# A change to a kernel

A Trainium2 kernel in raw Bass. Each change is traced through the code before it is run; then its result is given, and at the end why.

## The inputs

The reference program's inputs, by name, type and shape:

~~~text
x: float32 [8, 64, 224, 224]
L0_conv_W_id: float32 [64, 64, 3, 3]
L0_conv_b_id: float32 [64]
L0_conv_W_dl: float32 [64, 64]
L0_conv_b_dl: float32 [64]
L0_conv_W_al: float32 [64, 64]
L0_conv_b_al: float32 [64]
L0_conv_W1_low: float32 [4, 64]
L0_conv_W2_low: float32 [64, 4]
L0_conv_W_dh: float32 [192, 192]
L0_conv_b_dh: float32 [192]
L0_conv_W_ah: float32 [192, 192]
L0_conv_b_ah: float32 [192]
L0_conv_W1_high: float32 [12, 192]
L0_conv_W2_high: float32 [192, 12]
L0_conv_W_enc: float32 [64, 256, 3, 3]
L0_conv_b_enc: float32 [64]
~~~

## The kernel

This version passes the check below. Parts that the changes do not touch are left out, as marked.

~~~python
from collections import namedtuple
from contextlib import ExitStack
import numpy as np
import concourse.bass as bass
from concourse import mybir
ALU = mybir.AluOpType
ACT = mybir.ActivationFunctionType
AX = mybir.AxisListType
F32 = mybir.dt.float32
F16 = mybir.dt.float16
B, C, H, W = 8, 64, 224, 224
HW = H * W
G = 32
P = 128
HALF = H // 2
EPS = 1e-5
TAPS = 9
WP = W + 2
R = 8
NB = HALF // R
RH = R + 2
NT = 2 * W
XS = 3
NREC = HALF // 2
# ... lines 25 to 28 left out
LB = B - 1
# ... lines 30 to 32 left out
ER = 8
NE = H // ER
EH = ER + 2
CH = 4
NTILE = W // 4
NI = 6
NODES = [0.0, 0.75, -0.75, 1.5, -1.5]
STEP = 0.75
VW = NI * NTILE
MN = CH * NTILE
EN = ER * W // 2
D_EVEN_AT = 6952
SMALL_AT = 14136
KEPT = HALF - 7 * (1 + 2 + 4)
CG = 8
NGR = C // CG
HR = HALF
# ... lines 50 to 55 stand in the diff
          -0.8037387518059161, 0.49761866763201545, 0.02963552764599851, -0.07576571478927333]
MX = [0, 0, 6, 0, 0, 1, 1, 4, 5, 1, 3, 0, 0, 0, 3, 2]
MY = [0, 1, 0, 5, 2, 0, 2, 0, 0, 6, 0, 4, 6, 3, 5, 2]
NK = len(MX)
NF = 7
SUM_L = float(np.sum(DEC_LO) ** 3)
SUM_H = float(np.sum(DEC_LO) ** 2 * np.sum(DEC_HI))
NG = 2 * NF
# ... lines 64 to 69 left out
    at = np.array([[p ** k for p in NODES] + [1.0 if k == 3 else 0.0] for k in range(4)])
# ... lines 71 to 77 left out
def constants():
# ... lines 79 to 92 left out
    fw = np.zeros((H, 2, NI, NTILE))
    bt = input_transform()
    for t in range(NTILE):
        for j in range(NI):
# ... lines 97 to 105 stand in the diff
    for p in range(P):
        for k, q in enumerate((p ^ 1, p ^ C, p ^ 1 ^ C)):
# ... lines 108 to 116 left out
    inside = np.zeros((6, 3, 2, NTILE), np.float16)
    for ky in range(3):
        for kind in range(3):
# ... lines 120 to 122 left out
            else:
                inside[ky, kind] = -1.0
# ... lines 125 to 131 stand in the diff
        "ident": np.concatenate([np.eye(C), np.eye(C)], axis=0).astype(f),
        "pick": pick.astype(f),
        "dsum": dsum.astype(f),
        "inside": inside.reshape(6, 3 * 2 * NTILE),
# ... lines 136 to 142 stand in the diff
        def sem(stack, name):
            return stack.enter_context(nc.semaphore(name))
        ps = top.enter_context(nc.psum_tensor("ps", [P, 8, 512], F32))
        psum = [ps[:, i, :] for i in range(8)]
        partner = sb(top, "partner", [P, 3, P])
        mv_all = sb(top, "mv_all", [P, LB, 2])
        norm_all = sb(top, "norm_all", [P, B, 2])
        w_max = sb(top, "w_max", [P, 1])
        b_id = sb(top, "b_id", [P, 1])
        big = sb(top, "big", [P, 2 * ROWS])
        early, e_map = big[:, 0:2 * SX], big[:, 2 * SX:2 * ROWS]
        rows = [big[0:HALF, k * ROWS:k * ROWS + ROWS].rearrange("w (r s c) -> w r s c", r=HR, s=2) for k in range(2)]
        pool_of = sb(top, "pool_of", [P, C * W])
        e_max = sb(top, "e_max", [P, 4])
        einv = sb(top, "einv", [P, 1])
# ... lines 158 to 160 left out
        rows_out = [sem(top, f"rows_out{k}") for k in range(2)]
        step_in = [sem(top, f"step_in{k}") for k in range(2)]
        with ExitStack() as mid:
            images, ahead = main(nc, x, t, out, ps, psum, sb, sem, top, pool_of, early, e_map, partner, mv_all, norm_all, w_max, unit)
            shared = [sb(mid, f"shared{k}", [P, NI * 3 * C]) for k in range(2)]
            weff = [m[:, :].bitcast(F16).rearrange("p (s i y e) -> p s i y e", s=2, i=NI, y=3) for m in shared]
            late = 2 * SX + 4608
            u32 = big[:, late:late + 2 * NI * 3 * C].rearrange("p (s i y e) -> p s i y e", s=2, i=NI, y=3)
            late += 2 * NI * 3 * C
            b32, bn = [big[:, late + 4 * C * k:late + 4 * C * (k + 1)] for k in range(2)]
            late += 8 * C
            even = big[:, late:late + 4 * C].rearrange("p (k y e) -> p k y e", k=2, y=2)
# ... lines 173 to 175 left out
            at = [0]
            def carve(lanes, n, dt, pattern, **sizes):
# ... lines 178 to 193 stand in the diff
            assert spot == D_EVEN_AT - 4 * MN and 3 * GS <= spot <= 4 * GS - 7 * C
            ab = carve(P, 4 * MN, F32, "p (k a n) -> p k a n", k=2, a=2)
            d_even = carve(P, 2 * EH * VW, F16, "p (b r s n) -> p b r s n", b=2, r=EH, s=2)
            bw = carve(P, 2 * C, F16, "p (i e) -> p i e", i=4)
            records7 = carve(P, NREC * 6, F32, "p (n k) -> p n k", k=6)
            assert at[0] <= SMALL_AT
            spare = [m[:, TAPS * C:2 * TAPS * C] for m in shared]
# ... lines 201 to 210 left out
            def spread_max(pe):
                pe.wait_ge(emax_part, 5)
                pe.matmul(psum[7][:, 0:P], emx[:, 5:6].broadcast_to((P, P)), partner[:, 0, :], start=True, stop=True).then_inc(emax_all, 1)
            link = Link(cleared, einv_ready, b32_in, act_rows, dve_rows, first_split, emx, emax_part, emax_all, spread_max, sx, stat_in, unit)
            with ExitStack() as pre:
# ... lines 216 to 219 left out
                placed = {"wa_high": spare[1][0:96, 0:6 * C].rearrange("p (g n) -> p g n", g=2),
                          "w2_high": spare[1][0:12, 6 * C:9 * C],
# ... lines 222 to 231 stand in the diff
                    first.sync(sp)
# ... lines 233 to 253 left out
                    images.gpsimd(pool)
# ... lines 255 to 271 stand in the diff
        fh = sb(s1, "fh", [HALF, 2, NS1])
        records = sb(s1, "records", [HALF, C, 2, 6])
        w32 = shared[0][:, 0:TAPS * C].rearrange("p (t e) -> p t e", t=TAPS)
        wmx = sb(s1, "wmx", [P, 2])
        mhalf = sb(s1, "mhalf", [P, 1])
        lane_var = sb(s1, "lane_var", [P, 1])
# ... lines 278 to 283 stand in the diff
        z = sb(s1, "z", [12, 2])
        sg = sb(s1, "sg", [96, 3])
# ... lines 286 to 291 left out
        at = [2 * C]
# ... lines 293 to 308 left out
        w_in = sem(top, "w_in")
# ... lines 310 to 315 stand in the diff
        wmax_part = sem(top, "wmax_part")
# ... lines 317 to 325 left out
        row_ready = sem(top, "row_ready")
        normal = sem(top, "normal")
        dch = sem(top, "dch")
        t_done = sem(top, "t_done")
        s_ready = sem(top, "s_ready")
# ... lines 331 to 338 left out
        rows_first = sem(top, "rows_first")
# ... lines 340 to 361 left out
        FIRST = 24
        after = {"mean": 3, "variance": 9, "project": 15, "weigh": 23, "squeeze": 29, "excite": 33, "bias": 39,
                 "weights0": 45, "weights1": 49, "weights2": 53, "weights3": 57}
        stage_at = {n: s for s, n in after.items()}
        small, low_bank = psum[7], psum[6]
        def sync(sp):
            def load(k):
                wc, g = k // NGR, k % NGR
# ... lines 370 to 373 left out
            def write(k):
                wc, hh = part(k)
                sp.wait_ge(act_rows, scalar_rows(C * k + C))
                sp.wait_ge(dve_rows, vector_rows(C * k + C))
# ... lines 378 to 387 stand in the diff
            for s in range(2):
                sp.dma_start(w32[C * s:C * s + C, :, :], t["w_id"]).then_inc(w_in, 16)
                sp.dma_start(b_id[C * s:C * s + C, :], t["b_id"]).then_inc(w_in, 16)
            sp.dma_start(partner[:, :, :], t["partner"]).then_inc(consts_in, 16)
            for n in names:
                sp.dma_start(c3[n][(slice(None),) * len(t[n].shape)], t[n]).then_inc(consts_in, 16)
            for k in range(NGR, 2 * NGR):
# ... lines 395 to 397 left out
                sp.wait_ge(product, C + CG * g + CG)
                sp.wait_ge(measured, g + 1)
# ... lines 400 to 416 stand in the diff
                                 x[1, :, s * HALF + k * CR // 2:s * HALF + (k + 1) * CR // 2, :].rearrange("c h w -> c (h w)"))                      .then_inc(stat_in[k], 16)
            sp.wait_ge(ends_set, 1)
            for k in range(2):
# ... lines 420 to 433 stand in the diff
                for j in js:
                    for wc in range(2):
                        mm = pe.matmul(low_bank[:, j * NG:j * NG + NG], u_sum[:, wc, 2 * j:2 * j + 2, :].rearrange("w u c -> w (u c)"),
                                       c3["gw"][:, wc, :], start=(wc == 0), stop=(wc == 1))
                return mm
            def mean():
# ... lines 440 to 442 left out
                pe.matmul(small[:, 0:C], ones[:, :], mv[:, :, 0], start=True, stop=True).then_inc(mean_done, 1)
            def variance():
                pe.wait_ge(dev_ready, 1)
                pe.matmul(small[:, C:2 * C], ones[:, :], dev[:, 0, :], start=True, stop=True).then_inc(var_done, 1)
# ... lines 447 to 513 left out
            for k in range(4):
# ... lines 515 to 518 left out
                for c in range(C):
# ... lines 520 to 522 left out
                    elif n == 2 or hh == 0 and c % CG == 0:
                        pe.wait_ge(group_in[g], 32 * wc + 32)
# ... lines 525 to 536 left out
                    far_out = last_rows(psum[bank][0:HALF, :], 0, length)
                    pe.matmul(far_out, xg[g][:, far, c % CG, :], last_rows(fh[:, far, :], first, length),
# ... lines 539 to 545 stand in the diff
        def scalar(act):
# ... lines 547 to 558 left out
            def bias():
# ... lines 560 to 564 left out
                for j, kx, v in ((0, 0, -1.0), (3, 2, -64 / 27)):
                    for n in range(2):
# ... lines 567 to 579 stand in the diff
                        bank, _ = place(n)
                        act.wait_ge(product, n + 1)
                        length = HR + NF if hh == 0 else HR
                        ps = psum[bank][0:HALF, 0:2 * length].rearrange("w (s r) -> w s r", s=2)
# ... lines 584 to 587 left out
                    if k == LAST:
                        if c + 1 == after["excite"]:
                            excite()
# ... lines 591 to 597 stand in the diff
                        if c in (48, 52):
                            split_hi((c - 48) // 4)
            act.wait_ge(b32_in, 32)
        def vector(dve):
            count = [0]
            def step(ins):
                count[0] += 1
                ins.then_inc(dch, 1)
                dve.wait_ge(dch, count[0])
            def spread(pairs):
                return pairs.unsqueeze(2).broadcast_to((P, G, 2))
            def measure(k, c):
                wc, g = k // NGR, k % NGR
                if c == 0:
                    dve.wait_ge(group_in[g], 32 * wc + 32)
# ... lines 613 to 617 left out
            def aggregate(c):
                if c % CG == 0:
                    dve.wait_ge(measured, NGR + c // CG + 1)
                dve.bn_aggr(mv[:, c, :], records[:, c, :, :].rearrange("p a b -> p (a b)")).then_inc(aggregated, 1)
            gm = gmean.rearrange("p g a -> p (g a)")
            def mean():
# ... lines 624 to 629 stand in the diff
                dve.tensor_tensor(dev[:, 0, :], dev[:, 0, :], mv[:, :, 1], ALU.add).then_inc(dev_ready, 1)
                step(dve.tensor_tensor_reduce(masked[:, 0, :], gm, c3["ident"][:, :], -1.0, 0.0, ALU.mult, ALU.add,
                                              neg_m[:, 0:1]))
            def variance():
# ... lines 634 to 636 left out
                dve.tensor_tensor_reduce(masked[:, 1, :], gvar.rearrange("p g a -> p (g a)"), c3["ident"][:, :],
                                         1.0, 0.0, ALU.mult, ALU.add, lane_var[:, 0:1]).then_inc(var_ready, 1)
            def second_project():
# ... lines 640 to 658 left out
                ins.then_inc(s_ready, 1)
# ... lines 660 to 665 left out
            def weigh():
                dve.wait_ge(y_done, 1)
                for g in range(3):
                    m = C if g == 0 else 96
                    step(dve.tensor_tensor_reduce(junk[0:m, g, :], low_bank[0:m, 200 + NK * g:200 + NK * g + NK],
                                                  c3["pick"][0:m, g, :], 1.0, 0.0, ALU.mult, ALU.add,
                                                  yd[0:m, g:g + 1]))
# ... lines 673 to 680 stand in the diff
                dve.tensor_scalar(z[0:12, 1:2], low_bank[0:12, 257:258], 0.0, None, ALU.max).then_inc(z_ready, 1)
            def excite():
                dve.memset(inside[:, :, :, :], 0.0).then_inc(ends_set, 1)
            def bias():
# ... lines 685 to 694 left out
            def weights(k, part):
                sw, n = k // 2, k % 2
# ... lines 697 to 701 left out
                def node(i, w, p):
                    step(dve.scalar_tensor_tensor(u32[:, sw, i, ys, :], g[:, :, 1, :], p, w, ALU.mult, ALU.add))
# ... lines 704 to 710 stand in the diff
                if part == 1:
                    step(dve.scalar_tensor_tensor(q, g[:, :, 2, :], far * far, u32[:, sw, 0, ys, :], ALU.mult, ALU.add))
# ... lines 713 to 725 left out
            step(dve.memset(yd[:, :], 0.0))
# ... lines 727 to 733 stand in the diff
                                      apply_absolute_value=True).then_inc(wmax_part, 1)
# ... lines 735 to 738 left out
                for c in range(C):
                    n = C * k + c
                    if by_vector(n):
                        bank, _ = place(n)
                        dve.wait_ge(product, n + 1)
                        length = HR + NF if hh == 0 else HR
                        ps = psum[bank][0:HALF, 0:2 * length].rearrange("w (s r) -> w s r", s=2)
# ... lines 746 to 770 left out
            dve.reciprocal(einv[:, :], emx[:, 6:7]).then_inc(einv_ready, 1)
        def gpsimd(pool):
            pool.wait_ge(wmax_part, 1)
            pool.partition_all_reduce(wmx[:, 1:2], wmx[:, 0:1], P, bass.bass_isa.ReduceOp.max).then_inc(wmax_all, 1)
# ... lines 775 to 790 stand in the diff
                pool.wait_ge(s_high, 2 + u)
                pool.tensor_tensor(s_hl[u][:, :, :, 1, :].rearrange("w h r e -> w (h r) e"),
                                   s_in[u].rearrange("w h r e -> w (h r) e"),
                                   s_hl[u][:, :, :, 0, :].rearrange("w h r e -> w (h r) e"), ALU.subtract).then_inc(first_split, 1)
# ... lines 795 to 801 stand in the diff
        CHR, CHN = CR // 2, 2 * NCH
# ... lines 803 to 807 left out
        bias_summed = sem(top, "bias_summed")
# ... lines 809 to 819 stand in the diff
        conv_done = sem(top, "conv_done")
# ... lines 821 to 831 left out
        FIRST = EH - 1
        NCK = CHN * LB
        CPS = 8
        NU = 2 * NE
# ... lines 836 to 839 left out
        def fresh(step):
# ... lines 841 to 846 stand in the diff
        def rows_of(u):
            return CH - 1 if u == NU - 1 else CH
# ... lines 849 to 855 left out
        LATE = (ROWS - 2 * SX) // EN
# ... lines 857 to 868 stand in the diff
                if k >= 4:
                    sp.wait_ge(stat_used, k - 3)
                j, c = k // CHN, k % CHN
                for s in range(2):
                    sp.dma_start(sx[k % 4][C * s:C * s + C, :],
                                 x[j + 1, :, s * HALF + c * CHR:s * HALF + c * CHR + CHR, :].rearrange("c h w -> c (h w)"))\
# ... lines 875 to 882 stand in the diff
            sp.wait_ge(dve_rows, 3 * C // 2)
# ... lines 884 to 899 left out
        def tensor(pe):
            def gen(tile, lhs):
                k = tile if tile < FIRST else (tile - FIRST) % ER
                if tile in (0, 1, 1 + CH):
                    pe.wait_ge(first_split, 1 + (tile + CH - 1) // CH)
# ... lines 905 to 907 left out
                if k >= 3:
                    pe.wait_ge(lo_done, tile - 2)
                elif k == 2 and tile >= FIRST + ER:
# ... lines 911 to 929 stand in the diff
                o = o.rearrange("p (r t) -> p r t", t=NTILE)
                column = slice(0, 0) if i in (1, 2) else slice(NTILE - 1, NTILE) if v else slice(0, 1)
# ... lines 932 to 934 left out
                for n, (a, b, kind, cols) in enumerate(parts):
                    m = inside[:, kind:kind + 1, v, cols].broadcast_to((P, b - a, cols.stop - cols.start))
                    mm = pe.matmul(o[:, a:b, cols], bw[:, j, :], m, start=False, stop=(n == len(parts) - 1))
                return mm
            def conv(step, bank, pair):
                n = step % 2
                for place, i in enumerate(pair):
                    o = [psum[bank][C * s:C * s + C, MN * place:MN * place + MN] for s in range(2)]
                    pieces = [(a, b, sw, ky) for a, b in ((0, 0), (0, 1), (1, 0)) for sw in range(2) for ky in range(3)]
# ... lines 944 to 964 left out
            for step in range(NE):
# ... lines 966 to 986 left out
                if fresh(step):
                    pe.wait_ge(lo_done, tile_of(step, 6))
# ... lines 989 to 996 left out
            ahead.conv_rest(pe)
        def scalar(act):
# ... lines 999 to 1005 stand in the diff
                act.copy(s_hl[u % 2][:, :, :, 0, :].rearrange("w h r e -> w (h r) e"),
                         s_in[u % 2].rearrange("w h r e -> w (h r) e")).then_inc(s_high, 1)
            def put(step):
# ... lines 1009 to 1012 left out
                for k in range(4):
                    ins = act.activation(o[:, k, :], z_of(step)[:, k, :], ACT.Identity, scale=e_max[:, k:k + 1], bias=b_id[:, 0:1])
                ins.then_inc(map_done, 1)
# ... lines 1016 to 1022 stand in the diff
# ... lines 1023 to 1027 left out
            def positive(step):
                act.wait_ge(z_done, step + 1)
                act.activation(side_of(step), z_of(step), ACT.Relu, scale=99.0).then_inc(pos_done, 1)
            def copy_second(step):
# ... lines 1032 to 1036 left out
                act.activation(ab[:, 1, :, :], ps[:, 5:7, MN:2 * MN], ACT.Identity, bias=shift[:, 0:1]).then_inc(second_copied, 1)
            def high_weights(g):
                act.activation(of_nodes(weff[0], g), of_nodes(u32, g), ACT.Identity, scale=einv[:, 0:1]).then_inc(weights_high, 1)
# ... lines 1040 to 1064 left out
            for step in range(NE):
# ... lines 1066 to 1068 left out
                for k in range(fresh(step)):
                    hi(tile_of(step, k), m, 2 + k)
                    if step == 0:
# ... lines 1072 to 1081 stand in the diff
                    ahead.normed(act)
                    ahead.high(act, 0)
# ... lines 1084 to 1086 left out
                if step + 1 < NE:
                    act.wait_ge(lo_done, FIRST + ER * step)
                    act.copy(d[m][:, :, 0:2, :, :].rearrange("p a r s w -> p a (r s w)"),
                             d[step % 2][:, :, ER:EH, :, :].rearrange("p a r s w -> p a (r s w)")).then_inc(carried, 1)
# ... lines 1091 to 1098 stand in the diff
                    for k in range(4):
                        act.activation(e_max[:, k:k + 1], emx[:, 6:7], ACT.Copy, scale=0.01 * STEP ** k).then_inc(e_max_set, 1)
# ... lines 1101 to 1109 left out
        def vector(dve):
# ... lines 1111 to 1118 stand in the diff
                    return
# ... lines 1120 to 1124 left out
                if i == 1:
                    ins.then_inc(stat_used, 1)
                    if k % CHN == CHN - 1:
                        dve.wait_ge(stat_used, k + 1)
                        dve.bn_aggr(mv_all[:, k // CHN, :], records[:, :, :].rearrange("p a b -> p (a b)")).then_inc(aggregated, 1)
# ... lines 1130 to 1134 left out
            def outer(step):
# ... lines 1136 to 1139 left out
                dve.tensor_tensor(z[:, 3, :], psum[4][:, MN:2 * MN], z[:, 3, :], ALU.add).then_inc(z_done, 1)
# ... lines 1141 to 1143 left out
            for step in range(NE):
# ... lines 1145 to 1148 left out
                    dve.memset(d[m][:, :, EH - 1, :, :], 0.0).then_inc(pads_set, 1)
# ... lines 1150 to 1156 stand in the diff
                        outer(step - 1)
# ... lines 1158 to 1174 left out
                    now += 1
# ... lines 1176 to 1189 stand in the diff
                pool.tensor_tensor(of_nodes(weff[1], g), of_nodes(u32, g), of_nodes(weff[0], g), ALU.subtract).then_inc(weights_low, 1)
            def split_lo(u):
                pool.wait_ge(s_high, u - 1)
                pool.tensor_tensor(s_hl[u % 2][:, :, :, 1, :].rearrange("w h r e -> w (h r) e"),
                                   s_in[u % 2].rearrange("w h r e -> w (h r) e"),
                                   s_hl[u % 2][:, :, :, 0, :].rearrange("w h r e -> w (h r) e"), ALU.subtract).then_inc(s_split, 1)
            def inner(step):
                pool.wait_ge(ab_done, step + 1)
# ... lines 1198 to 1204 stand in the diff
                pool.tensor_tensor(z[:, 0, :], ab[:, 0, 0, :], ab[:, 0, 1, :], ALU.add)
# ... lines 1206 to 1209 left out
            def both_rows(step):
                pool.wait_ge(map_done, step + 1)
                if step % NB in MINIMAL:
                    rows = e_map[:, step * EN:(step + 1) * EN].rearrange("p (g q w) -> p g q w", g=2, q=2)
                    pool.tensor_tensor(rows[:, :, 1, :], rows[:, :, 1, :], rows[:, :, 0, :], ALU.add).then_inc(map_summed, 1)
            def leaky(step):
# ... lines 1216 to 1229 stand in the diff
            pool.wait_ge(bias_high, 1)
            pool.tensor_tensor(bw[32:38, :, :].rearrange("p i e -> p (i e)"), bn[32:38, :], b16[32:38, :], ALU.subtract).then_inc(bias_ready, 1)
# ... lines 1232 to 1268 left out
        def carve(n):
            late[0] += n
            return tail[:, late[0] - n:late[0]]
# ... lines 1272 to 1288 left out
        sums = pooled(AT_S, 2 * CH * W)
# ... lines 1290 to 1304 left out
        small = [SMALL_AT]
# ... lines 1306 to 1354 left out
        up, dn = slice(0, C), slice(C, P)
# ... lines 1356 to 1550 left out
        def product(pe, i, s, v, rows_of, bank, last):
            for kx in range(3):
                for h, u in ((0, 0), (1, 0), (0, 1)):
                    for r in range(2):
                        lanes = slice(C * r, C * r + C)
                        for k in range(2):
                            mm = pe.matmul(psum[bank + r][C * k:C * k + C, 0:NT], wt[i % 2][lanes, h, s, kx, :],
                                           v[u][lanes, rows_of(k), kx:kx + W], start=False, stop=last and kx == 2 and u == 1, skip_group_check=True)
            return mm
# ... lines 1560 to 1794 left out
        ahead = Ahead(load=load, weights_load=weights_load, dummies=dummies, pads=pads, norms=norms, spread=spread, build=build,
                      normed=lambda act: act.wait_ge(normed, 1), high=high, full=full, split=split, edges=edges, root=root_of, partners=partners,
                      sets=sets, spread_rows=spread_rows, clear=clear, first_seed=first_seed, conv_first=conv_first, conv_rest=conv_rest)
# ... lines 1798 to 1812 left out
        b_id=a["b_id"].reshape(C, 1),
# ... lines 1814 to 1835 left out
~~~

## The check

Each version is built for the chip and then run in the instruction-level simulator with its race detector on. The run must end, and the outputs must be finite and agree with the reference within bounds. A version can fail by a data race, a semaphore race, a deadlock, NaN or inf, wrong values, a read of memory that it has not written, or a refusal by the build. The simulator fills memory that was never written with NaN and refuses most reads of bytes that still belong to an earlier tile. The race detector takes semaphore waits and drains, with what follows from them, as order. Queue order serves between TensorE's matmuls and transposes, except in the row-tile case below; on another engine it does not order a compute instruction's write after an earlier compute instruction's read, whatever the distance. It also counts as data races, when nothing orders them, two engines on one PSUM bank and 32-partition quadrant, reads included; two matmuls from different row tiles of one tiling mode into one bank and quadrant; and two Pool instructions in which different Q7 cores both read or both write the same 16 partitions, the cores being counted from each operand's start partition. A wait on an engine's compute instruction covers its earlier compute instructions. Most reads of SBUF or PSUM bytes last written under another tensor's name are refused, padding included.

## Change 1, to the kernel above

~~~diff
--- before.py
+++ after.py
@@ -50,6 +50,9 @@
 GS = 2 * CG * HALF
 SX = CR * W
 ROWS = HR * P
+BLK = 56
+LANES = 64 + BLK
+HT = NTILE // 2
 DEC_LO = [-0.07576571478927333, -0.02963552764599851, 0.49761866763201545, 0.8037387518059161,
           0.29785779560527736, -0.09921954357684722, -0.012603967262037833, 0.0322231006040427]
 DEC_HI = [-0.0322231006040427, -0.012603967262037833, 0.09921954357684722, 0.29785779560527736,
@@ -97,9 +100,12 @@
             if 0 <= 4 * t - 1 + j < W:
                 fw[:, 0, :, t] += low[4 * t - 1 + j][:, None] * bt[:, j]
                 fw[:, 1, :, t] += high[4 * t - 1 + j][:, None] * bt[:, j]
-    fw = fw.reshape(H, 2 * VW)
-    fw_hi = fw.astype(np.float16)
-    fw_lo = (fw - fw_hi.astype(np.float64)).astype(np.float16)
+    fw = fw.reshape(H, 2 * NI, 2, HT).transpose(0, 2, 1, 3).reshape(H, 2 * VW)
+    blocks = np.zeros((2, BLK + 1, 2, 2 * VW))
+    blocks[:, :BLK] = np.roll(fw, 4, axis=0).reshape(2, 2, BLK, 2 * VW).transpose(1, 2, 0, 3)
+    blocks[0, BLK] = fw.sum(axis=0)
+    fw_hi = blocks.astype(np.float16)
+    fw_lo = (blocks - fw_hi.astype(np.float64)).astype(np.float16)
     total = moved.sum(axis=0)
     of_mean = np.outer(total, total).reshape(1, NG * NG).repeat(C, axis=0)
     partner = np.zeros((P, 3, P))
@@ -125,7 +131,7 @@
     f = np.float32
     return {
         "fh": fh.reshape(2, HALF, NS1).transpose(1, 0, 2).astype(f),
-        "fw": np.stack([fw_hi, fw_lo], 1).reshape(2, HALF, 2, 2 * VW).transpose(1, 0, 2, 3),
+        "fw": np.stack([fw_hi, fw_lo], 3),
         "gw": moved.reshape(2, HALF, NG).transpose(1, 0, 2).astype(f),
         "of_mean": of_mean.astype(f),
         "partner": partner.astype(f),
@@ -136,7 +142,7 @@
     }
 def conv_preact(nc, t, out):
     x = t["x"]
-    scratch = nc.dram_tensor("row_filtered", (2, HALF, H, P), F32, kind="Internal").ap()
+    scratch = nc.dram_tensor("row_filtered", (2, 2, BLK + 1, H, P), F32, kind="Internal").ap()
     with ExitStack() as top:
         def sb(stack, name, shape, dt=F32):
             return stack.enter_context(nc.sbuf_tensor(name, shape, dt))
@@ -178,16 +184,16 @@
                 v = pool_of[0:lanes, at[0]:at[0] + n]
                 at[0] += n
                 return (v if dt is F32 else v.bitcast(dt)).rearrange(pattern, **sizes)
-            s_in = [carve(HALF, 2 * CH * P, F32, "w (h r e) -> w h r e", h=2, r=CH) for k in range(2)]
+            s_in = [carve(LANES, 2 * CH * P, F32, "w (h r e) -> w h r e", h=2, r=CH) for k in range(2)]
             scale_row = carve(P, C, F32, "p c -> p c")
-            bias_row = carve(P, 2 * C, F32, "p (s c) -> p s c", s=2)
-            halo_hl = carve(HALF, 2 * P, F16, "w (h k e) -> w h k e", h=2, k=2)
+            at[0] += 2 * C
+            halo_hl = carve(LANES, 2 * P, F16, "w (h k e) -> w h k e", h=2, k=2)
             assert at[0] <= 2 * GS
-            fw = carve(HALF, 2 * 2 * VW, F16, "w (h b n) -> w h b n", h=2, b=2)
+            fw = carve(P, 2 * 2 * VW, F16, "w (h b n) -> w h b n", h=2, b=2)
             assert at[0] <= 3 * GS
-            s_hl = [carve(HALF, 2 * CH * P, F16, "w (h r k e) -> w h r k e", h=2, r=CH, k=2) for k in range(2)]
+            s_hl = [carve(LANES, 2 * CH * P, F16, "w (h r k e) -> w h r k e", h=2, r=CH, k=2) for k in range(2)]
             in_second = at[0] - 2 * CH * P
-            halo = pool_of[0:HALF, in_second:in_second + 2 * P].rearrange("w (h r e) -> w h r e", h=2, r=1)
+            halo = pool_of[0:LANES, in_second:in_second + 2 * P].rearrange("w (h r e) -> w h r e", h=2, r=1)
             assert in_second + 2 * P <= 3 * GS <= at[0]
             inside = carve(P, 3 * NTILE, F16, "p (a b n) -> p a b n", a=3, b=2)
             spot = at[0]
@@ -222,10 +228,10 @@
                           "ident": spare[0][:, 0:C], "wd_low": spare[0][0:C, C:2 * C]}
                 c3 = {n: placed[n] if n in placed else sb(pre, n, list(t[n].shape)) for n in names}
                 first = before_maps(nc, x, t, scratch, psum, sb, sem, rows, rows_out, step_in, xg, pool_of, spot, u_sum, mv, names, c3, partner, fw, halo, s_in,
-                                    s_hl, halo_hl, shared, spare, w_max, b_id, scale_row, bias_row, norm_all, u32, b32, even,
+                                    s_hl, halo_hl, shared, spare, w_max, b_id, scale_row, norm_all, u32, b32, even,
                                     inside, e_max, einv, top, d_even, bw, link)
             maps = encoder(nc, x, t, scratch, rows[1], rows_out, step_in, ps, psum, sb, sem, top, weff, u32, b32, bn, b16, shift, inside, e_max, einv, b_id, early,
-                           e_map, mv_all, fw, s_in, s_hl, halo_hl, d_even, ab, bw, records7, scale_row, bias_row, ahead, link)
+                           e_map, mv_all, fw, s_in, s_hl, halo_hl, d_even, ab, bw, records7, scale_row, ahead, link)
             with nc.Block() as block:
                 @block.sync
                 def _(sp):
@@ -255,17 +261,15 @@
 def scaled_rows(engine, v, scale_row):
     if v.shape[2] in (1, CH):
         vs = v.rearrange("w h r (s c) -> w (h r s) c", s=2)
-        return engine.tensor_tensor(vs, vs, scale_row[0:HALF, :].unsqueeze(1).broadcast_to(tuple(vs.shape)), ALU.mult)
+        return engine.tensor_tensor(vs, vs, scale_row[0:LANES, :].unsqueeze(1).broadcast_to(tuple(vs.shape)), ALU.mult)
     vs = v.rearrange("w h r (s c) -> w h (r s) c", s=2)
-    return engine.tensor_tensor(vs, vs, scale_row[0:HALF, :].unsqueeze(1).unsqueeze(1).broadcast_to(tuple(vs.shape)), ALU.mult)
-def shifted_rows(engine, v, bias_row):
-    bias = bias_row[0:HALF, :, :].rearrange("w s c -> w (s c)").unsqueeze(1)
-    if v.shape[2] in (1, CH):
-        vb = v.rearrange("w h r e -> w (h r) e")
-        return engine.tensor_tensor(vb, vb, bias.broadcast_to(tuple(vb.shape)), ALU.add)
-    return engine.tensor_tensor(v, v, bias.unsqueeze(1).broadcast_to(tuple(v.shape)), ALU.add)
+    return engine.tensor_tensor(vs, vs, scale_row[0:LANES, :].unsqueeze(1).unsqueeze(1).broadcast_to(tuple(vs.shape)), ALU.mult)
+def pieces(wc):
+    return ((2 * wc, 0, 4, 52), (2 * wc + 1, 52, 0, BLK), ((2 * wc + 2) % 4, 52 + BLK, 0, 4))
+def block_rows(scratch, g, n, r, count):
+    return scratch[:, g, 0:n, r:r + count, :].rearrange("h p r e -> p h (r e)")
 def before_maps(nc, x, t, scratch, psum, sb, sem, rows, rows_out, step_in, xg, pool_of, spot, u_sum, mv, names, c3, partner, fw, halo, s_in,
-                s_hl, halo_hl, shared, spare, w_max, b_id, scale_row, bias_row, norm_all, u32, b32, even, inside, e_max, einv,
+                s_hl, halo_hl, shared, spare, w_max, b_id, scale_row, norm_all, u32, b32, even, inside, e_max, einv,
                 top, d_even, bw, link):
     cleared, einv_ready, b32_in, act_rows, dve_rows, first_split, emx, emax_part, emax_all, _, sx, stat_in, unit = link
     with ExitStack() as s1:
@@ -278,6 +282,7 @@
         root = sb(s1, "root", [P, 1])
         newt = sb(s1, "newt", [P, 2])
         neg_m = sb(s1, "neg_m", [P, 1])
+        level = sb(s1, "level", [1, 2, C])
         yd = sb(s1, "yd", [96, 3])
         yb = sb(s1, "yb", [96, 3])
         y = sb(s1, "y", [96, 3])
@@ -310,6 +315,8 @@
         consts_in = sem(top, "consts_in")
         fw_in = sem(top, "fw_in")
         first_in = sem(top, "first_in")
+        level_set = sem(top, "level_set")
+        level_out = sem(top, "level_out")
         product = sem(top, "product")
         measured = sem(top, "measured")
         aggregated = sem(top, "aggregated")
@@ -378,10 +385,12 @@
                 first = 0
                 if k == 2:
                     first = FIRST
-                    sp.dma_start(scratch[wc, :, 0:FIRST, :].rearrange("w r e -> w (r e)"),
-                                 rows[hh][:, 0:FIRST, :, :].rearrange("w r s c -> w (r s c)")).then_inc(rows_first, 16)
-                sp.dma_start(scratch[wc, :, HR * hh + first:HR * hh + HR, :].rearrange("w r e -> w (r e)"),
-                             rows[hh][:, first:HR, :, :].rearrange("w r s c -> w (r s c)")).then_inc(rows_out[hh], 16)
+                    for j, w, p, n in pieces(wc):
+                        sp.dma_start(scratch[j // 2, j % 2, p:p + n, 0:FIRST, :].rearrange("w r e -> w (r e)"),
+                                     rows[hh][w:w + n, 0:FIRST, :, :].rearrange("w r s c -> w (r s c)")).then_inc(rows_first, 16)
+                for j, w, p, n in pieces(wc):
+                    sp.dma_start(scratch[j // 2, j % 2, p:p + n, HR * hh + first:HR * hh + HR, :].rearrange("w r e -> w (r e)"),
+                                 rows[hh][w:w + n, first:HR, :, :].rearrange("w r s c -> w (r s c)")).then_inc(rows_out[hh], 16)
             sp.dma_start(fh[:, :, :], t["fh"]).then_inc(fh_in, 16)
             for k in range(NGR):
                 load(k)
@@ -400,17 +409,21 @@
                 load(k)
             write(1)
             write(2)
+            sp.wait_ge(level_set, 2)
+            for h in range(2):
+                sp.dma_start(scratch[h, 0, BLK:BLK + 1, :, :], level.rearrange("a s c -> a (s c)").unsqueeze(1).broadcast_to((1, H, P))).then_inc(level_out, 16)
             sp.wait_ge(product, LAST * C + 3 * CG)
             sp.wait_ge(measured, 2 * NGR)
-            sp.wait_ge(rows_out[0], 16)
-            sp.wait_ge(rows_first, 16)
-            for wc in range(2):
-                sp.dma_start(halo[:, wc, :, :], scratch[wc, :, 0:1, :]).then_inc(first_in, 16)
+            sp.wait_ge(rows_out[0], 48)
+            sp.wait_ge(rows_first, 48)
+            sp.wait_ge(level_out, 32)
+            for g, n in ((0, BLK + 1), (1, BLK)):
+                lanes = slice(64 * g, 64 * g + n)
+                sp.dma_start(halo[lanes, :, 0, :], block_rows(scratch, g, n, 0, 1)).then_inc(first_in, 16)
                 for u in range(2):
-                    sp.dma_start(s_in[u][:, wc, :, :].rearrange("w r e -> w (r e)"),
-                                 scratch[wc, :, CH * u + 1:CH * u + CH + 1, :].rearrange("w r e -> w (r e)")).then_inc(first_in, 16)
-            sp.dma_start(fw, t["fw"]).then_inc(fw_in, 16)
-            sp.wait_ge(rows_out[0], 32)
+                    sp.dma_start(s_in[u][lanes, :, :, :].rearrange("w h r e -> w h (r e)"), block_rows(scratch, g, n, CH * u + 1, CH)).then_inc(first_in, 16)
+                sp.dma_start(fw[lanes, :, :, :], t["fw"][g, 0:n]).then_inc(fw_in, 16)
+            sp.wait_ge(rows_out[0], 96)
             for k in range(4):
                 for s in range(2):
                     sp.dma_start(sx[k][C * s:C * s + C, :],
@@ -420,14 +433,13 @@
                 sp.dma_start(inside[32 * k:32 * k + 6, :, :, :].rearrange("p a b c -> p (a b c)"), t["inside"]).then_inc(inside_in, 16)
             sp.wait_ge(brow_ready, 4)
             sp.wait_ge(ends_ready, 4)
-            sp.wait_ge(rows_out[0], 32)
+            sp.wait_ge(rows_out[0], 96)
             for lane in (0, 32):
                 sp.dma_start(b32[lane:lane + 6, :], brow.rearrange("a k y i e -> a (k y) (i e)")).then_inc(b32_in, 16)
             for u in range(2):
                 sp.wait_ge(first_split, 2 + u)
-                for wc in range(2):
-                    sp.dma_start(s_in[u][:, wc, :, :].rearrange("w r e -> w (r e)"),
-                                 scratch[wc, :, CH * (u + 2) + 1:CH * (u + 3) + 1, :].rearrange("w r e -> w (r e)"))\
+                for g, n in ((0, BLK + 1), (1, BLK)):
+                    sp.dma_start(s_in[u][64 * g:64 * g + n, :, :, :].rearrange("w h r e -> w h (r e)"), block_rows(scratch, g, n, CH * (u + 2) + 1, CH))\
                       .then_inc(step_in[u], 16)
         def tensor(pe):
             def project(js):
@@ -539,7 +551,7 @@
                               start=False, stop=True).then_inc(product, 1)
                     if k == LAST and c in stage_at:
                         stages[stage_at[c]]()
-            pe.wait_ge(fw_in, 16)
+            pe.wait_ge(fw_in, 32)
             pe.wait_ge(inside_in, 32)
             pe.wait_ge(act_rows, scalar_rows(4 * C - 2))
             pe.wait_ge(dve_rows, vector_rows(4 * C - 2))
@@ -567,13 +579,13 @@
                         g = psum[6 + n][0:1, 0:CUT[n + 1] - CUT[n]].rearrange("p (y x e) -> p y x e", x=3, e=C)
                         act.activation(brow[:, 1, 2 * n:2 + n, j, :], g[:, :, kx, :], ACT.Copy, scale=v).then_inc(ends_ready, 1)
             def split_hi(u):
-                act.wait_ge(normal, 4 + 2 * u)
+                act.wait_ge(normal, 2 + u)
                 act.copy(s_hl[u][:, :, :, 0, :].rearrange("w h r e -> w (h r) e"),
                          s_in[u].rearrange("w h r e -> w (h r) e")).then_inc(s_high, 1)
             for k in range(4):
                 wc, hh = part(k)
                 if k >= 2:
-                    act.wait_ge(rows_out[hh], 16)
+                    act.wait_ge(rows_out[hh], 48)
                 for c in range(C):
                     n = C * k + c
                     if not by_vector(n):
@@ -591,7 +603,7 @@
                         if c == after["bias"] + 1:
                             bias()
                         if c == 44:
-                            act.wait_ge(normal, 2)
+                            act.wait_ge(normal, 1)
                             act.copy(halo_hl[:, :, 0, :], halo[:, :, 0, :]).then_inc(s_high, 1)
                         if c == 52:
                             act.wait_ge(first_split, 1)
@@ -624,6 +636,8 @@
                 dve.wait_ge(mean_done, 1)
                 step(dve.tensor_reduce(pair[:, 0, :], small[:, 0:C].rearrange("p (g a) -> p g a", a=2), AX.X, ALU.add))
                 step(dve.tensor_scalar(gmean[:, :, :], spread(pair[:, 0, :]), 0.5 / HALF, None, ALU.mult))
+                for k, total in enumerate((SUM_L, SUM_H)):
+                    dve.tensor_scalar(level[:, k, :], gm[0:1, :], -total, None, ALU.mult).then_inc(level_set, 1)
                 dve.wait_ge(aggregated, C)
                 step(dve.tensor_tensor(dev[:, 1, :], mv[:, :, 0], gm[0:HALF, :], ALU.subtract))
                 step(dve.tensor_tensor(dev[:, 0, :], dev[:, 1, :], dev[:, 1, :], ALU.mult))
@@ -673,8 +687,6 @@
                 dve.tensor_tensor(y[:, :], yd[:, :], yb[:, :], ALU.add).then_inc(y_ready, 1)
                 dve.wait_ge(spread_done, 1)
                 dve.tensor_copy(scale_row[:, :], small[:, 2 * C:3 * C]).then_inc(row_ready, 1)
-                dve.tensor_scalar(bias_row[:, 0, :], small[:, 3 * C:4 * C], SUM_L, None, ALU.mult).then_inc(row_ready, 1)
-                dve.tensor_scalar(bias_row[:, 1, :], small[:, 3 * C:4 * C], SUM_H, None, ALU.mult).then_inc(row_ready, 1)
             def squeeze():
                 dve.wait_ge(z_done, 1)
                 dve.tensor_scalar(z[0:4, 0:1], low_bank[0:4, 256:257], 0.0, None, ALU.max).then_inc(z_ready, 1)
@@ -704,7 +716,7 @@
                 if part == 0:
                     dve.wait_ge(e_done, 2 + k)
                     dve.wait_ge(emx_set, 1)
-                    dve.wait_ge(rows_out[0], 32)
+                    dve.wait_ge(rows_out[0], 96)
                     dve.tensor_reduce(emx[:, k:k + 1], v, AX.X, ALU.max, apply_absolute_value=True).then_inc(emax_part, 1)
                     step(dve.tensor_copy(u32[:, sw, 0, ys, :], g[:, :, 0, :]))
                     step(dve.scalar_tensor_tensor(s, g[:, :, 2, :], near * near, u32[:, sw, 0, ys, :], ALU.mult, ALU.add))
@@ -727,7 +739,7 @@
             for k in range(4):
                 wc, hh = part(k)
                 if k >= 2:
-                    dve.wait_ge(rows_out[hh], 16)
+                    dve.wait_ge(rows_out[hh], 48)
                 if k == 1:
                     dve.wait_ge(w_in, 64)
                     dve.tensor_reduce(wmx[:, 0:1], w32[:, :, :].rearrange("p a b -> p (a b)"), AX.X, ALU.max,
@@ -775,16 +787,12 @@
             pool.wait_ge(dch, 1)
             pool.wait_ge(var_ready, 1)
             pool.tensor_tensor(root[:, :], lane_var[:, :], mhalf[:, :], ALU.pow).then_inc(root_ready, 1)
-            pool.wait_ge(row_ready, 3)
+            pool.wait_ge(row_ready, 1)
             pool.wait_ge(first_in, 96)
             scaled_rows(pool, halo, scale_row).then_inc(normal, 1)
-            pool.wait_ge(normal, 1)
-            shifted_rows(pool, halo, bias_row).then_inc(normal, 1)
             for u in range(2):
                 scaled_rows(pool, s_in[u], scale_row).then_inc(normal, 1)
-                pool.wait_ge(normal, 3 + 2 * u)
-                shifted_rows(pool, s_in[u], bias_row).then_inc(normal, 1)
-            pool.wait_ge(normal, 6)
+            pool.wait_ge(normal, 3)
             pool.wait_ge(s_high, 1)
             pool.tensor_tensor(halo_hl[:, :, 1, :], halo[:, :, 0, :], halo_hl[:, :, 0, :], ALU.subtract).then_inc(first_split, 1)
             for u in range(2):
@@ -795,7 +803,7 @@
         return Programs(sync, tensor, scalar, vector, gpsimd)
 def encoder(nc, x, t, scratch, rows_last, rows_out, step_in, ps, psum, sb, sem, top, weff, u32, b32, bn, b16, shift, inside, e_max, einv, b_id, early, e_map,
             mv_all,
-            fw, s_in, s_hl, halo_hl, d_even, ab, bw, records, scale_row, bias_row, ahead, link):
+            fw, s_in, s_hl, halo_hl, d_even, ab, bw, records, scale_row, ahead, link):
     cleared, einv_ready, b32_in, act_rows, dve_rows, first_split, emx, _, _, spread_max, sx, stat_in, unit = link
     with ExitStack() as s4:
         d = [d_even, sb(s4, "d_odd", [P, 2, EH, 2, VW], F16)]
@@ -809,11 +817,11 @@
         shift_set = sem(top, "shift_set")
         e_max_set = sem(top, "e_max_set")
         bias_ready = sem(top, "bias_ready")
-        normal = sem(top, "normal4")
         s_ready = sem(top, "s_ready4")
         s_high = sem(top, "s_high")
         s_split = sem(top, "s_split")
         gen_done = sem(top, "gen_done")
+        half_done = sem(top, "half_done")
         hi_done = sem(top, "hi_done")
         lo_done = sem(top, "lo_done")
         carried = sem(top, "carried")
@@ -841,6 +849,10 @@
             return 0 if step == NE - 1 else ER - 1 if step == NE - 2 else ER
         def tile_of(step, k):
             return FIRST + ER * step + k
+        def in_halves(v):
+            return v.rearrange("p s (i b t) -> p b (s i) t", b=2, t=HT)
+        def of_banks(q):
+            return ps[:, q:q + 2, 0:VW].rearrange("p b (m t) -> p b m t", t=HT)
         def banks_of(tile):
             k = tile if tile < FIRST else (tile - FIRST) % ER
             return (0, 2, 5)[k % 3]
@@ -857,12 +869,11 @@
         def sync(sp):
             def load(u):
                 if u == HALF // CH - 1:
-                    sp.wait_ge(rows_out[1], 80)
+                    sp.wait_ge(rows_out[1], 240)
                 sp.wait_ge(s_split, u - 3)
-                for wc in range(2):
-                    sp.dma_start(s_in[u % 2][:, wc, 0:rows_of(u), :].rearrange("w r e -> w (r e)"),
-                                 scratch[wc, :, CH * u + 1:CH * u + 1 + rows_of(u), :].rearrange("w r e -> w (r e)"))\
-                      .then_inc(step_in[u % 2], 16)
+                for g, n in ((0, BLK + 1), (1, BLK)):
+                    sp.dma_start(s_in[u % 2][64 * g:64 * g + n, :, 0:rows_of(u), :].rearrange("w h r e -> w h (r e)"),
+                                 block_rows(scratch, g, n, CH * u + 1, rows_of(u))).then_inc(step_in[u % 2], 16)
             def load_stats(k):
                 if k >= NCK:
                     return
@@ -875,8 +886,9 @@
                       .then_inc(stat_in[k % 4], 16)
             def write(k):
                 r = HR // 4 * k
-                sp.dma_start(scratch[1, :, HR + r:HR + r + HR // 4, :].rearrange("w r e -> w (r e)"),
-                             rows_last[:, r:r + HR // 4, :, :].rearrange("w r s c -> w (r s c)")).then_inc(rows_out[1], 16)
+                for j, w, p, n in pieces(1):
+                    sp.dma_start(scratch[j // 2, j % 2, p:p + n, HR + r:HR + r + HR // 4, :].rearrange("w r e -> w (r e)"),
+                                 rows_last[w:w + n, r:r + HR // 4, :, :].rearrange("w r s c -> w (r s c)")).then_inc(rows_out[1], 16)
             for u in (4, 5):
                 load(u)
             sp.wait_ge(act_rows, 5 * C // 2)
@@ -911,19 +923,23 @@
                     pe.wait_ge(ab_done, (tile - FIRST) // ER)
                 elif tile >= FIRST:
                     pe.wait_ge(lo_done, tile - 1)
-                for sw in range(2):
-                    def tiles(v):
-                        return v.rearrange("p (i t) -> p i t", i=NI)
-                    def both(v):
-                        return tiles(v)[:, :, 2:NTILE].rearrange("p i (h t) -> p i h t", h=2)[:, :, :, 13:27]
-                    o = psum[banks_of(tile) + sw][:, 0:VW]
-                    for k, (a, b) in enumerate(((0, 0), (0, 1), (1, 0))):
-                        v = fw[:, 1, b, sw * VW:sw * VW + VW]
-                        pe.matmul(tiles(o)[:, :, 15:NTILE], lhs[:, 1, a, :], tiles(v)[:, :, 15:NTILE], start=(k == 0), stop=False)
-                    for k, (a, b) in enumerate(((0, 0), (0, 1), (1, 0))):
-                        v = fw[:, 0, b, sw * VW:sw * VW + VW]
-                        pe.matmul(tiles(o)[:, :, 0:15], lhs[:, 0, a, :], tiles(v)[:, :, 0:15], start=False, stop=False)
-                        mm = pe.matmul(both(o), lhs[:, 0, a, :], both(v), start=False, stop=(k == 2))
+                q = banks_of(tile)
+                up, down = slice(0, BLK + 1), slice(64, LANES)
+                def product(lanes, h, k, half, first, count, start, stop):
+                    a, b = ((0, 0), (0, 1), (1, 0))[k]
+                    o, v = [m.rearrange("p (m t) -> p m t", t=HT)[:, :, first:first + count]
+                            for m in (psum[q + half][:, 0:VW], fw[lanes, h, b, half * VW:half * VW + VW])]
+                    return pe.matmul(o, lhs[lanes, h, a, :], v, start=start, stop=stop)
+                for k in range(3):
+                    product(down, 0, k, 0, 0, HT, k == 0, False)
+                    product(up, 1, k, 1, 0, HT // 2, k == 0, False)
+                    mm = product(up, 0, k, 1, HT // 2, HT // 2, False, False)
+                mm.then_inc(half_done, 1)
+                pe.wait_ge(half_done, tile + 1)
+                for k in range(3):
+                    product(up, 0, k, 0, 0, HT // 2, False, False)
+                    product(down, 1, k, 1, 0, HT, False, k == 2)
+                    mm = product(up, 1, k, 0, HT // 2, HT // 2, False, k == 2)
                 mm.then_inc(gen_done, 1)
             def add_bias(o, i, row):
                 j, v = (0, 1, 2, None, None, 3)[i], 1 if i == NI - 1 else 0
@@ -999,7 +1015,7 @@
             def hi(tile, slot, r):
                 act.wait_ge(gen_done, tile + 1)
                 q = banks_of(tile)
-                act.copy(d[slot][:, 0, r, :, :], ps[:, q:q + 2, 0:VW]).then_inc(hi_done, 1)
+                act.copy(in_halves(d[slot][:, 0, r, :, :]), of_banks(q)).then_inc(hi_done, 1)
             def split_hi(u):
                 act.wait_ge(s_ready, u - 1)
                 act.wait_ge(gen_done, CH * (u - 1) + 1)
@@ -1016,7 +1032,7 @@
             def scale(step):
                 act.wait_ge(ab_done, step + 1)
                 if step == LATE - 4:
-                    act.wait_ge(rows_out[1], 80)
+                    act.wait_ge(rows_out[1], 240)
                 if step == NE - 3:
                     act.wait_ge(stat_used, NCK)
                 if step:
@@ -1072,10 +1088,8 @@
                         between(tile_of(step, k))
                     if step and k == 2:
                         scale(step - 1)
-                    if step and k == 4 and 2 * step + 4 < NU:
-                        split_hi(2 * step + 4)
-                    if step and k == 6:
-                        positive(step - 1)
+                if step and step + 1 < NE:
+                    positive(step - 1)
                 if step == NE - 1:
                     scale(step - 1)
                     act.wait_ge(carried, NE - 1)
@@ -1091,8 +1105,10 @@
                 if step == 0:
                     inner_bias()
                     split_hi(4)
-                if step and 2 * step + 5 < NU:
-                    split_hi(2 * step + 5)
+                if step:
+                    for u in (2 * step + 4, 2 * step + 5):
+                        if u < NU:
+                            split_hi(u)
                 copy_second(step)
                 if step == 0:
                     split_hi(5)
@@ -1111,8 +1127,7 @@
             def lo(tile, slot, r):
                 dve.wait_ge(hi_done, tile + 1)
                 q = banks_of(tile)
-                dve.tensor_tensor(d[slot][:, 1, r, :, :], ps[:, q:q + 2, 0:VW], d[slot][:, 0, r, :, :], ALU.subtract)\
-                   .then_inc(lo_done, 1)
+                dve.tensor_tensor(in_halves(d[slot][:, 1, r, :, :]), of_banks(q), in_halves(d[slot][:, 0, r, :, :]), ALU.subtract).then_inc(lo_done, 1)
             def stat(j):
                 k, i = j // 2, j % 2
                 if k >= NCK:
@@ -1150,7 +1165,7 @@
                 now = 16 * (step - 1)
                 for k in range(fresh(step)):
                     lo(tile_of(step, k), m, 2 + k)
-                    if step:
+                    if step and k % 4 == 3:
                         stat(now)
                         now += 1
                     if step and k == 5:
@@ -1176,14 +1191,10 @@
             ahead.split(dve, 1)
             outer(NE - 1)
         def gpsimd(pool):
-            def normal_rows(u, halves=(0, 1)):
+            def normal_rows(u):
                 v = s_in[u % 2][:, :, 0:rows_of(u), :]
-                if 0 in halves:
-                    pool.wait_ge(step_in[u % 2], 32 * (u // 2))
-                    scaled_rows(pool, v, scale_row).then_inc(normal, 1)
-                if 1 in halves:
-                    pool.wait_ge(normal, u - 1)
-                    shifted_rows(pool, v, bias_row).then_inc(s_ready, 1)
+                pool.wait_ge(step_in[u % 2], 32 * (u // 2))
+                scaled_rows(pool, v, scale_row).then_inc(s_ready, 1)
             def low_weights(g):
                 pool.wait_ge(weights_high, g + 1)
                 pool.wait_ge(weights_full, g + 1)
@@ -1198,7 +1209,7 @@
                 if step:
                     pool.wait_ge(leaky_done, step)
                 if step == LATE - 3:
-                    pool.wait_ge(rows_out[1], 80)
+                    pool.wait_ge(rows_out[1], 240)
                 if step == NE - 2:
                     pool.wait_ge(stat_used, NCK)
                 z, side = z_of(step), side_of(step)
@@ -1216,14 +1227,13 @@
                 pool.wait_ge(pos_done, step + 1)
                 pool.tensor_tensor(z_of(step), z_of(step), side_of(step), ALU.add).then_inc(leaky_done, 1)
             normal_rows(2)
-            normal_rows(3, (0,))
+            normal_rows(3)
             pool.wait_ge(gen_done, 1)
             pool.wait_ge(b32_in, 32)
             for a in range(2):
                 pool.memset(d[0][:, a, 0, :, :], 0.0).then_inc(cleared, 1)
             pool.memset(bw[:, :, :], 0.0).then_inc(cleared, 1)
             split_lo(2)
-            normal_rows(3, (1,))
             split_lo(3)
             low_weights(0)
             pool.wait_ge(weights_low, 1)
~~~

### Trace

1. Hunks, in order.
- Constants: BLK=56, LANES=120, HT=28. `fw` is reordered by tile half and cut into blocks plus a total row.
- `scratch` becomes (2,2,57,H,P).
- Carves: `s_in`, `s_hl`, `halo`, `halo_hl` go to 120 lanes and `fw` to P lanes. `bias_row` goes, but its 2*C columns stay skipped.
- `shifted_rows` goes; `pieces` and `block_rows` are new.
- New `level` tile, semaphores `level_set`, `level_out`, `half_done`. `normal4` goes.
- Each row write becomes three DMAs, so thresholds become 48, 96 and 240.
- The first loads go by block.
- `normal` counts become 1, 2, 3; `row_ready` becomes 1.
- `gen` is split by row halves; `hi`/`lo` go through `in_halves`/`of_banks`.
- ScalarE moves `positive` and the splits after its tile loop; VectorE runs `stat` in the loop only at `k % 4 == 3`; Pool drops the shifts.

2. Does the row placement agree with the filter placement? `np.roll(fw, 4)` puts w = 56j-4+p in block j, with j = 2h+g after the transpose. `pieces(0)` gives (0,0,4,52), (1,52,0,56), (2,108,0,4): w 0..51 at p 4..55 of block 0, 52..107 in block 1, 108..111 at p 0..3 of block 2. `pieces(1)` gives w 112..163 at p 4..55 of block 2, 164..219 in block 3, 220..223 at p 0..3 of block 0. The writes index `scratch[j // 2, j % 2]`, that is [h, g]. They match.

3. Are the skipped blocks really zero? Tile t uses y = 4t-1..4t+4. Half 0 (t 0..27) takes block 1 everywhere, block 0 at t 0..13, block 2 at t 14..27. Half 1 takes block 3 everywhere, block 2 at t 28..41, block 0 at t 42..55. The old code's left half covered t 0..28 and 42..55 and its right half t 15..55. At t=29, y=115 needed no w below 112, so the reach is at most 3 back; at t=14, y=60 needed no w above 111, so it is at most 51 forward. t=14 starts at y=55, w>=52, past block 0. t=28 starts at w>=108, past block 1. t=42 starts at w>=164, past block 2. t=13 ends at 56+51=107, inside block 1; t=27 ends at 112+51=163, inside block 2. The wrap at t=55 is in block 0. The left-out lines building `low` limit this to those reaches: the `7 * (1 + 2 + 4)` in `KEPT` makes 49 forward.

4. Is the mean added once per column? Row 56 exists only in `up`, for h=0 and h=1. Every (half, t) column has exactly one `up` product over the three split terms, so the total row enters once. `level` holds -SUM times the mean, and `scaled_rows` multiplies it by `scale_row`. The old bias is equal if small[3C:4C] was -mean times scale. `neg_m` points that way, but the spread itself is left out.

5. Is `level` ready? VectorE writes it after `step(...gmean...)`, which waits on `dch`; two increments meet `level_set >= 2`. Its DMA writes all H rows for both h; `level_out >= 32` precedes every block read. Group 1 reads only 56 rows, so scratch[:,1,56] is never read. VectorE reaches `mean` at c=3 of the last pass, whose wait `rows_out[1] >= 48` is met by `write(1)`, issued earlier, so Sync does not block it.

6. DMA counts. `first_in` gets 2*(1+2)*16 = 96; `fw_in` gets 32. Could `rows_out[0] >= 48` be met by a mixture of write 0 and write 2? The engines wait 48 before filling that buffer for k=2, and `write(2)` waits for those rows, so write 0 has landed first. `rows_out[1]` totals 48+4*48 = 240. Each later load adds 32, and `normal_rows(2)` and `(3)` ask 32.

7. Lanes 57..63: who wrote them? Pool scales 0:120, while DMA fills 0:57 and 64:120. The old carve asserts against GS place these columns over the input groups; `xg` has HALF lanes, so 57..63 hold finite values of the same `pool_of`. The carving of `xg` is left out, though `product >= LAST*C + 3*CG` supports it. Repeated scaling there feeds no matmul, as `gen` takes 0:57 and 64:120. `s_hl` at those lanes is written by the ScalarE copy. Lanes 112..119 come from the new DMAs.

8. Row tiles. K=57 at partition 0 and K=56 at 64 are different row tiles. The Trainium skill's PSUM page says such writes to one bank may collide and software must order them. First batch: down to q, up to q+1. Then `pe.wait_ge(half_done, tile + 1)`; the wait covers the earlier matmuls. Second batch: up to q, down to q+1. Tile 0 waits for 1, tile 20 for 21, and the last tile likewise. The next tile uses another bank pair of (0, 2, 5), from tile 8 (bank 5) to tile 9 (bank 0) too.

9. Accumulation flags. Bank q starts with down over all 336 columns. Bank q+1 starts with up over t 0..13 at k=0, which clears the bank, so t 14..27 overwrites at its first write and adds later. The PSUM page states that rule. The last matmul into each bank carries stop.

10. Evacuation. `in_halves` gives free dims 2, 12, 28 with steps 28, 56, 1; merging s and i works since 336 = 6*56. `of_banks` gives 2, 12, 28 in the same order. Three free dims fit the 3-D patterns the skill gives for `tensor_tensor`.

11. `normal`: halo 1, u=0 2, u=1 3; ScalarE waits 1, then 2+u. `halo` lies under `s_hl[1]`, and the wait `first_split >= 1` at c=52 precedes `split_hi(1)`. In the encoder `s_ready >= u-1` counts Pool's scales in order, and the wait on `step_in` guards each one.

12. Does the ScalarE move deadlock? Step 1: tiles 17..24 use u=4 and 5, split at the end of step 0. Then u=6 needs gen_done 21 and u=7 needs 25, both supplied by step 1's own tiles. Step 25 splits 54 and 55, the last. `positive(step-1)` now precedes `split_hi(2*step+4)`; a cycle would need Pool to run that `split_lo` before `inner(step-1)`. Pool's loop is left out, so this stays open.

13. `stat` now advances 2 halves in the loop instead of 8. With fresh=7 at NE-2 the old count already varied, so the left-out remainder probably runs from `now`. The row loads that later chunks delay are for a later step, as step s consumes u=2s+2 and 2s+3.

14. Weighing. No printed line gives a certain fault. The riskiest new access is the two row tiles sharing a bank, closed by `pe.wait_ge(half_done, tile + 1)`. The remaining risk is a deadlock through the moved `positive` and splits against Pool's unseen order. The forecast is a pass.

Verdict before the run: it passes the check (chance of passing: 71 in 100).

### Result

The version passed the check. It also gave the right result on a Trainium2 chip.

## Why change 1 passed

A near version failed with a data race:

~~~text
PsumBankConflict: PSUM bank conflict (core 0): PE WRITE(ps) and the earlier PE WRITE(ps) both use PSUM bank 0, partitions 0-31, and nothing orders them: the earlier instruction is PE instruction #586 and engine PE is only synchronized with PE instructions through #575. PSUM collision: two Tensor Engine matmuls from different row tiles (stationary operands at SBUF partitions 64 and 0, tiling mode 64x128) write the same PSUM bank quadrant (partitions 0-127 and 0-127) without ordering. The PE array runs different row tiles of one tiling mode concurrently; on trn2 this is NRT error 1004 (PSUM_COLLISION) at 4 or more fp32 columns per matmul and silently wrong sums at 1-2 columns.
[cut]
~~~

From that version to this one:

~~~diff
--- before.py
+++ after.py
@@ -822,4 +822,5 @@
         s_split = sem(top, "s_split")
         gen_done = sem(top, "gen_done")
+        half_done = sem(top, "half_done")
         hi_done = sem(top, "hi_done")
         lo_done = sem(top, "lo_done")
@@ -933,7 +934,9 @@
                     product(down, 0, k, 0, 0, HT, k == 0, False)
                     product(up, 1, k, 1, 0, HT // 2, k == 0, False)
-                    product(up, 0, k, 1, HT // 2, HT // 2, False, False)
+                    mm = product(up, 0, k, 1, HT // 2, HT // 2, False, False)
+                mm.then_inc(half_done, 1)
+                pe.wait_ge(half_done, tile + 1)
                 for k in range(3):
-                    product(up, 0, k, 0, 0, HT // 2, False, k == 2)
+                    product(up, 0, k, 0, 0, HT // 2, False, False)
                     product(down, 1, k, 1, 0, HT, False, k == 2)
                     mm = product(up, 1, k, 0, HT // 2, HT // 2, False, k == 2)
~~~

The change replaces two 112-lane halves by four blocks at stationary partitions 0 and 64. Each tile's bank pair `q`, `q+1` is therefore written from two row tiles. The message puts both in tiling mode 64x128. The Trainium skill's page on PSUM says that different row tiles may not write one bank at the same time, and that software must order them.

`gen` avoids this in two batches. In the first, `down` writes only bank `q` and `up` only bank `q+1`; in the second they swap. Row tiles within a batch may run together, because they never share a bank. The swap is the dangerous place. `mm.then_inc(half_done, 1)` on the last matmul of the first batch and `pe.wait_ge(half_done, tile + 1)` keep it right, and a wait on an engine's compute instruction covers its earlier compute instructions.

The near version has the same batches without that pair of lines. Its message reports PE against PE in bank 0, "stationary operands at SBUF partitions 64 and 0", with nothing ordering them. Bank 0 is `q` in `(0, 2, 5)`, so the pair is likely a first-batch `down` product and a second-batch `up` product. The message names PE instruction #586 but not the other's code line. The `stop` flag that this version drops from the second-batch `product(up, 0, ...)` is not what the message reports.

The trace in hindsight. Step 8 decided the case: it set the two row tiles against each bank, and closed on the wait with `tile + 1`, at 1, 21 and the last tile. That is the line whose absence fails in the near version.

Step 12 left open whether Pool's unseen loop could deadlock with the moved `positive` and splits; the passing run settles that. Step 13 guessed at the left-out remainder of the `stat` calls ("probably runs from `now`"), and the pass shows no failure there. Steps 3, 4, 5 and 7 also rested partly on left-out lines: the filter reach, the spread of the mean, the stage call, and the carving of `xg`. The right outputs support them.

To carry over. When a contraction is cut into blocks at different stationary start partitions, list which row tile writes each PSUM bank, and check that a wait or an explicit drain, not TensorE queue order, separates two row tiles of one tiling mode that write the same bank and quadrant.
